# A change to a kernel

A Trainium2 kernel in raw Bass. Each change is traced through the code before it is run; then its result is given, and at the end why.

## The inputs

From the reference program:

~~~python
kernel_name = 'mk_seq_preln_d1_jaxref_r4_edf942'
_drawn_inputs = setup_inputs
def setup_inputs(seed: int=0):
    np.random.seed(seed)
    _w = jnp.asarray
    def _L0_attn_setup():
        import jax, jax.numpy as jnp
        import numpy as np
        import math
        B, S, D = (8, 512, 256)
        def _trunc_normal(key, shape, fan_in, fan_out):
            std = math.sqrt(2.0 / (fan_in + fan_out))
            return jax.random.truncated_normal(key, -3.0, 3.0, shape, jnp.float32) * std
        key = jax.random.key(seed)
        kx, kq, kk, kv, ko = jax.random.split(key, 5)
        return {'in_features': jax.random.normal(kx, (B, S, D), jnp.float32), 'Wq': _trunc_normal(kq, (D, D), D, D), 'Wk': _trunc_normal(kk, (D, D), D, D), 'Wv': _trunc_normal(kv, (D, D), D, D), 'Wo': _trunc_normal(ko, (D, D), D, D)}
    _L0_attn_in = _L0_attn_setup()
    def _L0_ffn_setup():
        import jax, jax.numpy as jnp
        import numpy as np
        E = 8
        D = 256
        H = 512
        TOP_K = 2
        key = jax.random.key(seed)
        k_x, k_g, k_w1, k_w2 = jax.random.split(key, 4)
        B, S = (4, 512)
        inp = {'input': jax.random.normal(k_x, (B, S, D), dtype=jnp.float32), 'Wg': jax.random.normal(k_g, (D, E), dtype=jnp.float32) * 0.02, 'W1': jax.random.normal(k_w1, (E, D, H), dtype=jnp.float32) * 0.02, 'b1': jnp.zeros((E, H), dtype=jnp.float32), 'W2': jax.random.normal(k_w2, (E, H, D), dtype=jnp.float32) * 0.02, 'b2': jnp.zeros((E, D), dtype=jnp.float32)}
        return inp
    _L0_ffn_in = _L0_ffn_setup()
    _d = {'L0_attn_in_features': _L0_attn_in['in_features'], 'L0_attn_Wq': _L0_attn_in['Wq'], 'L0_attn_Wk': _L0_attn_in['Wk'], 'L0_attn_Wv': _L0_attn_in['Wv'], 'L0_attn_Wo': _L0_attn_in['Wo'], 'L0_ffn_Wg': _L0_ffn_in['Wg'], 'L0_ffn_W1': _L0_ffn_in['W1'], 'L0_ffn_b1': _L0_ffn_in['b1'], 'L0_ffn_W2': _L0_ffn_in['W2'], 'L0_ffn_b2': _L0_ffn_in['b2']}
    _x0 = _d['L0_attn_in_features']
    _d['L0_attn_in_features'] = jax.random.normal(jax.random.fold_in(jax.random.key(seed), 1), (1, 4096, 256), dtype=_x0.dtype)
    del _x0
    return _d
def setup_inputs(seed=0):
    import zlib
    import numpy as np
    out = dict(_drawn_inputs(seed))
    spreads = {'L0_ffn_b1': (0.0, 0.365), 'L0_ffn_b2': (0.0, 0.1)}
    factors = {}
    for name, (base, spread) in spreads.items():
        noise = np.random.default_rng([zlib.crc32(name.encode()), seed]).standard_normal(out[name].shape)
        drawn = base * np.exp(spread * noise) if base else spread * noise
        out[name] = jnp.asarray(drawn.astype(out[name].dtype))
    for name, factor in factors.items():
        out[name] = (out[name] * factor).astype(out[name].dtype)
    return out
~~~

## The kernel

This version passes the check below. Parts that the changes do not touch are left out, as marked.

~~~python
from contextlib import ExitStack
import numpy as np
import concourse.bass as bass
from concourse import mybir
F32, F32R, I32, U32 = (mybir.dt.float32, mybir.dt.float32r, mybir.dt.int32, mybir.dt.uint32)
ALU, ACT, AX = mybir.AluOpType, mybir.ActivationFunctionType, mybir.AxisListType
P = 128
S, D, E, H = 4096, 256, 8, 512
DC, HC = D // P, H // P
QB = 512
NB = S // QB
TB = QB // P
NT = S // P
NP2 = NT // 2
SCALE = 1.0 / float(np.sqrt(D))
EPS = 1e-5
LOW = -3.0e38
REGION = S + P
ZERO_TILE = E * REGION
ROW = D + 4
C_TOK, C_E1, C_GD, C_G2 = D, D + 1, D + 2, D + 3
FT = 2 * S // P + E
# ... lines 23 to 28 stand in the diff
def moe_block(nc, x, wq, wk, wv, wo, wg, w1, b1, w2, b2, out):
    xg = nc.dram_tensor("xg_rows", (ZERO_TILE + P, ROW), F32, kind="Internal").ap()
    x_tiles = x[0].rearrange("(n p) d -> p n d", p=P)
    out_tiles = out.rearrange("(n p) d -> p n d", p=P)
    es = ExitStack()
    with es:
        def sb(name, shape, dt=F32, stack=es):
            return stack.enter_context(nc.sbuf_tensor(name, shape, dt))
        def sem(name):
            return es.enter_context(nc.semaphore(name))
        ident = sb("ident", [P, P])
        ones = sb("ones", [P, P])
        upper = sb("upper", [P, P])
        causal = sb("causal", [P, P])
        half_neg = sb("half_neg", [P, 2])
        iota_e = sb("iota_e", [P, E])
        lane = sb("lane", [P, 1])
        tok_ids = sb("tok_ids", [P, NT], I32)
        wg_sb = sb("wg_sb", [P, DC, E])
        cum = sb("cum", [P, E])
        pad_row = sb("pad_row", [P, ROW])
        tile_e = sb("tile_e", [P, FT])
        tab_rows = sb("tab_rows", [P, FT], I32)
# ... lines 52 to 62 left out
        v_hi, v_lo = (A(n, [P, NT, D], F32R) for n in ("v_hi", "v_lo"))
# ... lines 64 to 68 left out
        pt_hi, pt_lo = (A(n, [P, TB, P], F32R) for n in ("pt_hi", "pt_lo"))
# ... lines 70 to 100 left out
        B = lambda name, shape, dt=F32: sb(name, shape, dt, ff)
        w1_hi, w1_lo = (B(n, [P, E, DC, H], F32R) for n in ("w1_hi", "w1_lo"))
        w2_hi, w2_lo = (B(n, [P, E, HC, D], F32R) for n in ("w2_hi", "w2_lo"))
# ... lines 104 to 138 left out
        x2_ready, x2t_ps, x2t_sb, logits_ps = map(sem, ("x2_ready", "x2t_ps", "x2t_sb", "logits_ps"))
        top_chain, top_ready, hot_chain, hot_ready = map(sem, ("top_chain", "top_ready", "hot_chain", "hot_ready"))
        ex_ready, rank_ps, cum_ready, slot_chain, slots_ready = map(
            sem, ("ex_ready", "rank_ps", "cum_ready", "slot_chain", "slots_ready"))
# ... lines 143 to 146 left out
        w1_loaded = [sem(f"w1_loaded{e}") for e in range(E)]
        w2_loaded = [sem(f"w2_loaded{e}") for e in range(E)]
        fb_loaded, w1_hi_done, w2_hi_done, w1_done, w2_done = map(
            sem, ("fb_loaded", "w1_hi_done", "w2_hi_done", "w1_done", "w2_done"))
# ... lines 151 to 157 left out
        def over_blocks(eng, body):
            body(0)
            with eng.Fori(1, NB - 1) as qb:
                body(qb)
            body(NB - 1)
        def over_chunks(eng, qb, body):
            if isinstance(qb, int) and qb == 0:
                return
            with eng.Fori(0, qb) as kc:
                body(kc)
        def has_next(qb):
            return not (isinstance(qb, int) and qb == NB - 1)
        def tile(qb, j):
            return qb * TB + j
        def routed(qb, j, back):
            if isinstance(qb, int):
                t = tile(qb, j) - back
                return (t if t >= 0 else None), t % TB
            return tile(qb, j) - back, (j - back) % TB
        def apart(eng):
            eng.nop(nofuse=True)
        def word_registers(eng):
            return [eng.alloc_register(f"{w}_word_{eng.engine.name}") for w in ("last", "next")]
# ... lines 181 to 194 left out
        def _(sp):
            for n, w in enumerate((wq, wk, wv, wo)):
# ... lines 197 to 215 left out
            def load_ffn_first():
                sp.wait_ge(scores_saved, chunk0(NB, 0))
                for e in range(E):
                    sp.dma_start(w1_lo[:, e].bitcast(F32), w1[e].rearrange("(c p) n -> p c n", p=P)
                                 ).then_inc(w1_loaded[e], 16)
# ... lines 221 to 226 left out
            def body(qb):
                nxt = has_next(qb)
                if nxt:
                    load_pair(qb + 1, 0)
                    load_pair(qb + 1, 1)
                for j in range(TB):
                    t1, j1 = routed(qb, j, 1)
                    if nxt and j in (1, 2):
                        store_xt(qb + 1, j - 1)
                    if not nxt and j == TB - 1:
                        load_ffn_first()
                    if t1 is not None:
                        store_x1(t1, j1)
                    if nxt or j < TB - 1:
                        load_residual(tile(qb, j) + 1, (j + 1) % TB)
            over_blocks(sp, body)
            for i, e in enumerate(W2_ORDER):
                sp.wait_ge(pv_done, chunk0(NB - 1, TB - 1) + i + 1)
                sp.dma_start(w2_lo[:, e].bitcast(F32), w2[e].rearrange("(c p) n -> p c n", p=P)
                             ).then_inc(w2_loaded[e], 16)
            store_x1(NT - 1, TB - 1)
# ... lines 248 to 253 left out
            for k in range(4):
                sp.wait_ge(scattered[k], 32 * (NT // 4))
            for k in range(2):
                sp.wait_ge(added[k], 16)
                sp.wait_ge(x1_stored[k], 16 * (NT // 2))
# ... lines 259 to 267 left out
            with sp.Fori(1, FT // FU) as r:
# ... lines 269 to 273 left out
        def _(pe):
# ... lines 275 to 313 left out
            def values(nb, k):
# ... lines 315 to 318 left out
                elif not (isinstance(nb, int) and nb == 0):
# ... lines 320 to 336 left out
            def queries_rest(nb):
# ... lines 338 to 341 left out
                for m, bank in enumerate((ps_x, ps_v)):
# ... lines 343 to 354 left out
            def transpose_probs(n, blocks):
                pe.wait_ge(probs_ready, n + 1)
                for b in range(blocks):
# ... lines 358 to 361 left out
                    elif b == 1:
# ... lines 363 to 366 left out
                        pe.wait_ge(pt_done, 2 * n + (1 if blocks > 2 else 2))
                    if b == 2:
                        pe.wait_ge(pt_done, 2 * n + 2)
                    ins = three(ps_o[:, j % 2], [((pt_hi[:, b], pt_lo[:, b]),
                                                  (v_hi[:, v0 + b] if isinstance(v0, int) else
                                                   v_hi[:, bass.ds(v0 + b, 1), :].rearrange("p a d -> p (a d)"),
                                                   v_lo[:, v0 + b] if isinstance(v0, int) else
                                                   v_lo[:, bass.ds(v0 + b, 1), :].rearrange("p a d -> p (a d)")))],
                                start=first and b == 0, stop=b == blocks - 1, check=False)
                ins.then_inc(pv_done, 1)
            def transpose_x2(t, j):
                pe.wait_ge(x2_ready, t + 1)
                for c in range(DC):
                    ins = nc.tensor.transpose(ps_r[:, c * P:(c + 1) * P], rows[:, j, c * P:(c + 1) * P], ident[:])
                ins.then_inc(x2t_ps, 1)
            def logits(t):
                pe.wait_ge(x2t_sb, t + 1)
                for c in range(DC):
                    ins = nc.tensor.matmul(ps_r[:, D:D + E], x2t[:, c], wg_sb[:, c], start=(c == 0), stop=(c == DC - 1))
                ins.then_inc(logits_ps, 1)
            def rank(t):
                pe.wait_ge(hot_ready, t + 1)
# ... lines 389 to 400 stand in the diff
                if t5 is not None:
# ... lines 402 to 410 stand in the diff
            values(0, 0)
            transpose_pair(0, 1)
            values(0, 1)
            queries_first(0)
            queries_rest(0)
            pe.wait_ge(q_done, 1)
            scores(0, 0, 0, P)
            def body(qb):
                nxt = has_next(qb)
                for j in range(TB):
                    t, n0, n1 = tile(qb, j), chunk0(qb, j), chunk0(qb, j) + qb + 1
                    if nxt and j == 2:
                        values(qb + 1, 0)
                        transpose_pair(qb + 1, 1)
                    if nxt and j == 3:
                        values(qb + 1, 1)
                    routing(qb, j)
                    if nxt and j == 1:
                        transpose_pair(qb + 1, 0)
                    transpose_probs(n0, j + 1)
                    if j < TB - 1:
                        pe.wait_ge(q_done, 2 * qb + 2)
                        scores(n1, j + 1, qb * QB, (j + 2) * P)
                    elif nxt:
                        pe.wait_ge(q_done, 2 * (qb + 1) + 1)
                        scores(n1, 0, (qb + 1) * QB, P)
                        scores(n1 + 1, 0, qb * QB, QB)
                    pe.wait_ge(v_done, 2 * (qb + 1))
                    if not (isinstance(t, int) and t < 2):
                        pe.wait_ge(x1_done, t - 1)
                    weigh_values(n0, j, j + 1, qb * TB, True)
                    def chunk(kc):
                        transpose_probs(n0 + 1 + kc, TB)
                        if j < TB - 1:
                            scores(n1 + 1 + kc, j + 1, kc * QB, QB)
# ... lines 446 to 459 stand in the diff
            def transpose_rows(t, u, early):
                pe.wait_ge(xf_loaded[u], 16 * (t // FU + 1) if isinstance(t, int) else 16 * early)
                if not (isinstance(t, int) and t < 2):
                    pe.wait_ge(fx_done, t - 1)
                for c in range(DC):
                    ins = nc.tensor.transpose(ps[:, 2 + u % 2, c * P:(c + 1) * P], xf[:, u, c * P:(c + 1) * P], ident[:])
                ins.then_inc(fx_ps, 1)
            def up(t, u, e):
                pe.wait_ge(fx_done, t + 1)
                if not (isinstance(t, int) and t < 2):
                    pe.wait_ge(h_done, t - 1)
                w = lambda m, c: m[:, bass.ds(e, 1), c, :].rearrange("p a n -> p (a n)")
                three(ps[:, u % 2, :], [((fx_hi[:, u % 2, c], fx_lo[:, u % 2, c]), (w(w1_hi, c), w(w1_lo, c)))
                                        for c in range(DC)]).then_inc(h_ps, 1)
            def down(t, u, e):
                pe.wait_ge(ht_done, t + 1)
                if not (isinstance(t, int) and t < 2):
                    pe.wait_ge(y_biased, t - 1)
                w = lambda m, c: m[:, bass.ds(e, 1), c, :].rearrange("p a n -> p (a n)")
                three(ps[:, 6 + u % 2, 0:D], [((ht_hi[:, u % 2, c], ht_lo[:, u % 2, c]), (w(w2_hi, c), w(w2_lo, c)))
                                              for c in range(HC)]).then_inc(y_ps, 1)
            def transpose_h(t, u):
# ... lines 482 to 488 left out
            pe.wait_ge(w1_done, E)
            def turn(t, u, r):
# ... lines 491 to 493 left out
                if not (isinstance(t, int) and t < 2):
                    if isinstance(t, int) and t == 2:
                        pe.wait_ge(w2_done, E)
# ... lines 497 to 505 left out
            with pe.Fori(1, FT // FU - 1) as r:
# ... lines 507 to 517 left out
        def _(act):
# ... lines 519 to 525 left out
            def xs_high(nb, k):
# ... lines 527 to 531 left out
                elif not (isinstance(nb, int) and nb == 0):
# ... lines 533 to 562 left out
            def routing(qb, j):
                t2, _ = routed(qb, j, 2)
                if t2 is not None and (not isinstance(t2, int) or t2 < NT):
                    act.wait_ge(x2t_ps, t2 + 1)
                    if not (isinstance(t2, int) and t2 == 0):
                        act.wait_ge(logits_ps, t2)
                    copy(x2t[:].rearrange("p c n -> p (c n)"), ps_r[:, 0:D]).then_inc(x2t_sb, 1)
            def gate_exp(qb, j):
                t3, j3 = routed(qb, j, 3)
                if t3 is not None and (not isinstance(t3, int) or t3 < NT):
                    act.wait_ge(top_ready, t3 + 1)
                    k = j3 % 2
                    if not (isinstance(t3, int) and t3 < 2):
                        act.wait_ge(row_ready, t3 - 1)
                    nc.scalar.activation(ex[:, k:k + 1], top[:, k, 0:1], ACT.Exp, bias=top[:, k, 1:2],
                                         scale=-1.0).then_inc(ex_ready, 1)
# ... lines 579 to 591 left out
            def weights_high(hi, raw_at, loaded, done, e):
                act.wait_ge(loaded[e], 16)
                copy(hi[:, e].rearrange("p c n -> p (c n)"), raw_at[:, e].bitcast(F32).rearrange("p c n -> p (c n)")
                     ).then_inc(done, 1)
            def body(qb):
                nxt = has_next(qb)
                for j in range(TB):
                    n0 = chunk0(qb, j)
                    pt_high(n0, j + 1)
                    routing(qb, j)
                    if nxt and j == 1:
                        xs_high(qb + 1, 0)
                    if nxt and j == 2:
                        v_high(qb + 1, 0)
                        xs_high(qb + 1, 1)
                    if nxt and j == 3:
                        v_high(qb + 1, 1)
                    def chunk(kc):
                        exps(n0 + 1 + kc, j, s_sb[:, j % 2, bass.ds(kc * QB, QB)], QB, bass.ds(kc, 1))
                        pt_high(n0 + 1 + kc, TB)
                    if nxt or j < TB - 1:
                        over_chunks(act, qb, chunk)
                    else:
# ... lines 615 to 621 stand in the diff
                        diagonal_exps(qb + 1, 0)
                    if nxt and j == 2:
# ... lines 624 to 639 stand in the diff
            def fx_high(t, u):
                act.wait_ge(fx_ps, t + 1)
                if not (isinstance(t, int) and t < 2):
                    act.wait_ge(h_ps, t - 1)
                copy(fx_hi[:, u % 2].rearrange("p c n -> p (c n)"), ps[:, 2 + u % 2, 0:D]).then_inc(fx_hi_done, 1)
            def ht_high(t, u):
                act.wait_ge(ht_ps, t + 1)
                if not (isinstance(t, int) and t < 2):
                    act.wait_ge(y_ps, t - 1)
                nc.scalar.activation(ht_hi[:, u % 2].rearrange("p c n -> p (c n)"), ps[:, 4 + u % 2, :], ACT.Relu
                                     ).then_inc(ht_hi_done, 1)
            def y_gated(t, u, half):
                act.wait_ge(y_biased, t + 1)
                act.wait_ge(gate_ready, t + 1)
                if not (isinstance(t, int) and t < 2):
                    act.wait_ge(added[u % 2], 16 * (half + 1))
                nc.scalar.activation(y_sb[:, u % 2], y_b[:, u % 2], ACT.Copy, scale=gate[:, u:u + 1]).then_inc(y_done, 1)
            fx_high(0, 0)
            def turn(t, u, r):
                if not (isinstance(t, int) and t == FT - 1):
                    fx_high(t + 1, (u + 1) % FU)
                ht_high(t, u)
# ... lines 662 to 665 left out
            with act.Fori(1, FT // FU - 1) as r:
# ... lines 667 to 673 left out
        def _(dve):
# ... lines 675 to 718 left out
            def save_diagonal(n, qb, j):
                dve.wait_ge(scores_ps, n + 1)
                if not (isinstance(n, int) and n <= 1):
                    dve.wait_ge(probs_ready, chunk0(qb, j - 1) if j else chunk0(qb - 1, TB - 1))
                m = run_max[:, j % 2:j % 2 + 1]
                if j:
                    V.tensor_scalar(s_diag[:, j % 2, 0:j * P], ps_s[:, 0:j * P], 1.0, LOW, ALU.mult,
                                    ALU.max, accum_out=m).then_inc(diag_part, 1)
                    dve.wait_ge(diag_part, qb * (TB - 1) + j)
# ... lines 728 to 768 left out
            def x2_normalise(t, j, turn4):
                k = j % 2
                dve.wait_ge(rstd2_ready, t + 1)
                if not (isinstance(t, int) and t < 4):
                    dve.wait_ge(scattered[j], 32 * turn4)
                V.tensor_scalar(rows[:, j, 0:D], x1[:, k], mv2[:, k, 0:1], rstd2[:, k, 1:2], ALU.subtract, ALU.mult
                                ).then_inc(x2_ready, 1)
            def choose(t, j):
                k = j % 2
                dve.wait_ge(logits_ps, t + 1)
                if not (isinstance(t, int) and t < 2):
                    dve.wait_ge(hot_ready, t - 1)
                apart(dve)
                V.max(top[:, k], ps_r[:, D:D + E]).then_inc(top_chain, 1)
                dve.wait_ge(top_chain, t + 1)
                apart(dve)
                V.max_index(top_i[:, k], top[:, k], ps_r[:, D:D + E]).then_inc(top_ready, 1)
            def slots(t, j):
                k = j % 2
                dve.wait_ge(rank_ps, t + 1)
                dve.wait_ge(ex_ready, t + 1)
                if not (isinstance(t, int) and t < 2):
                    dve.wait_ge(row_ready, t - 1)
                for c in range(2):
                    V.tensor_tensor_reduce(junk[:, c], ps_r[:, D + 16:D + 16 + E], hot[:, k, c], 1.0, 0.0, ALU.mult,
                                           ALU.add, slot_f[:, k, c:c + 1])
                V.tensor_scalar(den[:, 0:1], ex[:, k:k + 1], 1.0, None, ALU.add).then_inc(slot_chain, 1)
                dve.wait_ge(slot_chain, t + 1)
                V.reciprocal(den[:, 1 + k:2 + k], den[:, 0:1]).then_inc(slots_ready, 1)
            def routing(qb, j):
                t2, _ = routed(qb, j, 2)
                t3, j3 = routed(qb, j, 3)
                t4, j4 = routed(qb, j, 4)
                live = lambda t: t is not None and (not isinstance(t, int) or t < NT)
                if live(t2) and live(t3):
                    dve.wait_ge(x2t_sb, t2 + 1)
                if live(t3):
                    choose(t3, j3)
                if t4 is not None:
                    slots(t4, j4)
            def t1_half(qb, j):
                return 2 * qb + (j - 1) // 2 + 1
            x_statistics(0, 0)
            x_normalise(0, 0)
            dve.wait_ge(wstage_hi, 2)
            low(wb_lo[:].rearrange("p c n -> p (c n)"), ps_x[:], wb_hi[:].rearrange("p c n -> p (c n)")
                ).then_inc(wstage_sb, 1)
            x_statistics(0, 1)
            xs_low(0, 0)
            x_normalise(0, 1)
            v_low(0, 0)
            xs_low(0, 1)
            v_low(0, 1)
            q_low_first(0)
            q_low_rest(0)
            dve.wait_ge(consts_ready, 1)
            save_diagonal(0, 0, 0)
            negate_max(0, 0, 1)
            def weights_low(lo, hi, hi_done, done, i, e):
                dve.wait_ge(hi_done, i + 1)
                flat = lambda m: m[:, e].rearrange("p c n -> p (c n)")
                V.tensor_tensor(flat(lo), flat(lo).bitcast(F32), flat(hi).bitcast(F32), ALU.subtract).then_inc(done, 1)
            def body(qb):
                nxt = has_next(qb)
                for j in range(TB):
                    t, n0, n1 = tile(qb, j), chunk0(qb, j), chunk0(qb, j) + qb + 1
                    t1, j1 = routed(qb, j, 1)
                    pt_low(n0, j + 1)
                    if j < TB - 1:
                        save_diagonal(n1, qb, j + 1)
                    elif nxt:
                        save_diagonal(n1, qb + 1, 0)
                        save_scores(n1 + 1, 0, qb * QB)
                    if nxt and j == 0:
                        x_statistics(qb + 1, 0)
                    if nxt and j == 1:
                        xs_low(qb + 1, 0)
                    if nxt and j == 2:
                        v_low(qb + 1, 0)
                        xs_low(qb + 1, 1)
                    if nxt and j == 3:
                        v_low(qb + 1, 1)
                    def chunk(kc):
                        pt_low(n0 + 1 + kc, TB)
                        if j < TB - 1:
                            save_scores(n1 + 1 + kc, j + 1, kc * QB)
                        elif nxt:
                            save_scores(n1 + 2 + kc, 0, kc * QB)
                    if not (isinstance(qb, int) and qb == 0):
                        chunk(0)
                    routing(qb, j)
                    if not (isinstance(qb, int) and qb < 2):
                        chunk(1)
                    if t1 is not None:
                        attention_out(t1, j1, n0, t1_half(qb, j))
                    if nxt and j == 1:
                        x_normalise(qb + 1, 1)
# ... lines 866 to 872 stand in the diff
                    if j < TB - 1:
# ... lines 874 to 880 stand in the diff
                        x_statistics(qb + 1, 1)
                    if nxt and j == 2:
                        q_low_first(qb + 1)
                    if nxt and j == 3:
                        q_low_rest(qb + 1)
            body(0)
            body(1)
            body(2)
            with dve.Fori(3, NB - 1) as qb:
# ... lines 890 to 904 stand in the diff
                ins.then_inc(tab_chain, 1)
                dve.wait_ge(tab_chain, link_n[0])
            dve.wait_ge(counts_ps, 1)
            V.tensor_copy(pad_slot[:], ps_s[:, 0:E]).then_inc(pads_ready, 1)
            link(V.scalar_tensor_tensor(cnt[:, 0], iota_e[:], -float(REGION), ps_s[:, 0:E], ALU.mult, ALU.add))
            link(V.tensor_scalar(cnt[:, 1], cnt[:, 0], 1.0 / P, (P - 1.0) / P - 127.5 / 256, ALU.mult, ALU.add))
            link(V.tensor_copy(cnt_i[:], cnt[:, 1]))
            link(V.tensor_copy(cnt[:, 2], cnt_i[:]))
            link(V.tensor_tensor_scan(cnt[:, 3], ones[:, 0:E], cnt[:, 2], 0.0, ALU.mult, ALU.add))
            over_t = lambda ap: ap[:, None, :].to_broadcast([P, FT, E])
            link(V.tensor_tensor(past[:], iota_t[:, :, None].to_broadcast([P, FT, E]), over_t(cnt[:, 3]), ALU.is_ge))
            V.tensor_reduce(tmpf[:, 0, :], past[:], AX.X, ALU.add)
            link(V.tensor_scalar(cnt[:, 1], cnt[:, 2], -float(P), float(REGION), ALU.mult, ALU.add))
            V.tensor_tensor(past_tiles[:], past[:], over_t(cnt[:, 2]), ALU.mult)
            link(V.tensor_tensor(past[:], past[:], over_t(cnt[:, 1]), ALU.mult))
            link(V.tensor_reduce(tmpf[:, 1, :], past[:], AX.X, ALU.add))
            link(V.scalar_tensor_tensor(tmpf[:, 1, :], iota_t[:], float(P), tmpf[:, 1, :], ALU.mult, ALU.add))
            V.tensor_scalar(tile_e[:], tmpf[:, 0, :], E - 1.0, None, ALU.min)
            link(V.tensor_scalar(tmpf[:, 1, :], tmpf[:, 1, :], float(ZERO_TILE), None, ALU.min))
            V.tensor_copy(tab_rows[:], tmpf[:, 1, :]).then_inc(tab_ready, 1)
            link(V.tensor_tensor(digit[:], digit[:], tile_e[:].rearrange("p (r u) -> p r u", u=FU), ALU.mult))
            link(V.tensor_reduce(cnt_w[:], digit[:], AX.X, ALU.add))
            V.tensor_copy(tab_words[:], cnt_w[:]).then_inc(tab_ready, 1)
            V.tensor_reduce(tmpf[:, 1, :], past_tiles[:], AX.X, ALU.add)
            link(V.tensor_scalar(tmpf[:, 0, :], tmpf[:, 0, :], float(E), float(FT), ALU.is_ge, ALU.mult))
            link(V.tensor_tensor(tmpf[:, 1, :], tmpf[:, 0, :], tmpf[:, 1, :], ALU.add))
            link(V.tensor_tensor(tmpf[:, 1, :], tmpf[:, 1, :], iota_t[:], ALU.min))
            V.tensor_copy(fence[:], tmpf[:, 1, :]).then_inc(tab_ready, 1)
            def add_b1(t, u, e):
                dve.wait_ge(h_ps, t + 1)
                if not (isinstance(t, int) and t < 2):
                    dve.wait_ge(ht_ps, t - 1)
                V.tensor_tensor(h_sb[:, u % 2], ps[:, u % 2, :],
                                b1_sb[:, bass.ds(e, 1), :].rearrange("p a n -> p (a n)"), ALU.add).then_inc(h_done, 1)
            def fx_low(t, u):
                dve.wait_ge(fx_hi_done, t + 1)
                low(fx_lo[:, u % 2].rearrange("p c n -> p (c n)"), ps[:, 2 + u % 2, 0:D],
                    fx_hi[:, u % 2].rearrange("p c n -> p (c n)")).then_inc(fx_done, 1)
            def ht_low(t, u):
                dve.wait_ge(ht_hi_done, t + 1)
                V.scalar_tensor_tensor(ht_lo[:, u % 2].rearrange("p c n -> p (c n)"), ps[:, 4 + u % 2, :], 0.0,
                                       ht_hi[:, u % 2].rearrange("p c n -> p (c n)").bitcast(F32), ALU.max,
                                       ALU.subtract).then_inc(ht_done, 1)
            def add_b2(t, u, e):
                dve.wait_ge(y_ps, t + 1)
                if not (isinstance(t, int) and t < 2):
# ... lines 951 to 957 stand in the diff
            dve.wait_ge(fb_loaded, 32)
            def turn(t, u):
                add_b1(t, u, expert(words, u))
                if not (isinstance(t, int) and t == FT - 1):
                    fx_low(t + 1, (u + 1) % FU)
                if not (isinstance(t, int) and t < 2):
                    add_b2(t - 2, (u - 2) % FU, expert(words, u - 2))
                ht_low(t, u)
            regs = word_registers(dve)
            load_word(dve, regs, 0)
            dve.reg_mov(regs[0], regs[1])
            words = next_words(dve, regs)
            load_word(dve, regs, 1)
            for u in range(FU):
                turn(u, u)
            with dve.Fori(1, FT // FU - 1) as r:
                words = next_words(dve, regs)
                for u in range(FU):
                    turn(r * FU + u, u)
                    if u == FU // 2:
                        load_word(dve, regs, r + 1)
            words = next_words(dve, regs)
# ... lines 980 to 984 left out
        def _(pool):
# ... lines 986 to 1010 left out
            link(G.iota(tok_ids[:], pattern=[[P, NT]], base=0, channel_multiplier=1))
# ... lines 1012 to 1032 left out
            def x1_rsqrt(t, j):
                k = j % 2
                pool.wait_ge(x1_stats, t + 1)
                if not (isinstance(t, int) and t < 2):
                    pool.wait_ge(x2_ready, t - 1)
                G.tensor_tensor(rstd2[:, k, 1:2], rstd2[:, k, 0:1], half_neg[:, 0:1], ALU.pow).then_inc(rstd2_ready, 1)
            def one_hots(t, j):
                k = j % 2
                pool.wait_ge(top_ready, t + 1)
                if not (isinstance(t, int) and t == 0):
                    add_choices(t - 1)
                if not (isinstance(t, int) and t < 2):
                    pool.wait_ge(slots_ready, t - 1)
                apart(pool)
                G.tensor_copy(top_f[:, k], top_i[:, k, 0:2]).then_inc(hot_chain, 1)
                pool.wait_ge(hot_chain, 3 * t + 1)
                apart(pool)
                G.tensor_copy(rows[:, j, C_E1:C_E1 + 1], top_f[:, k, 0:1])
                for c in range(2):
                    G.tensor_scalar(hot[:, k, c], iota_e[:], top_f[:, k, c:c + 1], None, ALU.is_equal
                                    ).then_inc(hot_chain, 1)
                pool.wait_ge(hot_chain, 3 * t + 3)
                G.tensor_tensor(mask[:], hot[:, k, 0], hot[:, k, 1], ALU.add).then_inc(hot_ready, 1)
# ... lines 1056 to 1060 left out
            def prepare_row(t, j):
                k = j % 2
                pool.wait_ge(slots_ready, t + 1)
                apart(pool)
                G.tensor_tensor(rows[:, j, C_G2:C_G2 + 1], ex[:, k:k + 1], den[:, 1 + k:2 + k], ALU.mult
                                ).then_inc(row_chain, 1)
                G.tensor_copy(slot_i[:, j], slot_f[:, k])
                G.tensor_copy(rows[:, j, C_TOK:C_TOK + 1].bitcast(I32), tok_ids[:, bass.ds(t, 1)])
                pool.wait_ge(row_chain, t + 1)
                apart(pool)
                G.tensor_scalar(rows[:, j, C_GD:C_GD + 1], rows[:, j, C_G2:C_G2 + 1], -2.0, 1.0, ALU.mult, ALU.add
                                ).then_inc(row_ready, 1)
            def scatter(t, j):
                pool.wait_ge(row_ready, t + 1)
                apart(pool)
                for c in range(2):
                    G.indirect_dma_start(out=xg, out_offset=bass.IndirectOffsetOnAxis(ap=slot_i[:, j, c:c + 1].bitcast(U32), axis=0),
                                         in_=rows[:, j, :], in_offset=None).then_inc(scattered[j], 16)
            def body(qb):
                nxt = has_next(qb)
                for j in range(TB):
                    if nxt and j < 2:
                        x_rsqrt(qb + 1, j)
                    t1, j1 = routed(qb, j, 1)
                    t3, j3 = routed(qb, j, 3)
                    t4, j4 = routed(qb, j, 4)
                    if t3 is not None:
                        one_hots(t3, j3)
                    if t1 is not None:
                        x1_rsqrt(t1, j1)
                    if t4 is not None:
# ... lines 1092 to 1105 stand in the diff
            def read_columns(t, u, r):
                pool.wait_ge(xf_loaded[u], 16 * (r + 1))
                if not (isinstance(t, int) and t < FU):
                    pool.wait_ge(y_done, t - FU + 1)
                apart(pool)
                G.tensor_copy(dest[:, u:u + 1], xf[:, u, C_TOK:C_TOK + 1].bitcast(I32))
                G.tensor_copy(e_now[:, u:u + 1], tile_e[:, bass.ds(t, 1)]).then_inc(meta_chain, 1)
                pool.wait_ge(meta_chain, 3 * t + 1)
                apart(pool)
                G.tensor_scalar(gsel[:, u:u + 1], xf[:, u, C_E1:C_E1 + 1], e_now[:, u:u + 1], None, ALU.is_equal
                                ).then_inc(meta_chain, 1)
                pool.wait_ge(meta_chain, 3 * t + 2)
                G.tensor_tensor(gsel[:, u:u + 1], gsel[:, u:u + 1], xf[:, u, C_GD:C_GD + 1], ALU.mult).then_inc(meta_chain, 1)
                pool.wait_ge(meta_chain, 3 * t + 3)
                G.tensor_tensor(gate[:, u:u + 1], gsel[:, u:u + 1], xf[:, u, C_G2:C_G2 + 1], ALU.add).then_inc(gate_ready, 1)
            def add_rows(t, u):
                pool.wait_ge(y_done, t + 1)
                pool.wait_ge(gate_ready, t + 1)
                before = pool.value_load(fence[0:1, bass.ds(t, 1)], min_val=0, max_val=FT)
                for k in range(2):
                    pool.wait_ge(added[k], ((before + (1 - k)) >> 1) * 16 + 16)
                apart(pool)
# ... lines 1128 to 1135 left out
            with pool.Fori(1, FT // FU) as r:
# ... lines 1137 to 1159 left out
~~~

## The check

Each version is built for the chip and then run in the instruction-level simulator with its race detector on. The run must end, and the outputs must be finite and agree with the reference within bounds. A version can fail by a data race, a semaphore race, a deadlock, NaN or inf, wrong values, a read of memory that it has not written, or a refusal by the build. The simulator fills memory that was never written with NaN and refuses most reads of bytes that still belong to an earlier tile. The race detector takes semaphore waits and drains, with what follows from them, as order. Queue order serves between TensorE's matmuls and transposes, except in the row-tile case below; on another engine it does not order a compute instruction's write after an earlier compute instruction's read, whatever the distance. It also counts as data races, when nothing orders them, two engines on one PSUM bank and 32-partition quadrant, reads included; two matmuls from different row tiles of one tiling mode into one bank and quadrant; and two Pool instructions in which different Q7 cores both read or both write the same 16 partitions, the cores being counted from each operand's start partition. A wait on an engine's compute instruction covers its earlier compute instructions. Most reads of SBUF or PSUM bytes last written under another tensor's name are refused, padding included.

## Change 1, to the kernel above

~~~diff
--- before.py
+++ after.py
@@ -23,6 +23,7 @@
 E_BITS = E.bit_length() - 1
 FU = 8
 W2_ORDER = (E - 1,) + tuple(range(E - 1))
+LAST_PARTS = ((0, 4), (4, 6), (6, NB - 1))
 OUT_ROWS = S + P
 def chunk0(qb, j):
     return 2 * qb * (qb + 1) + j * (qb + 1)
@@ -389,12 +390,12 @@
                 nc.tensor.matmul(ps_r[:, D + 16:D + 16 + E], upper[:], mask[:], start=True, stop=False)
                 nc.tensor.matmul(ps_r[:, D + 16:D + 16 + E], ones[:], cum[:], start=False, stop=True
                                  ).then_inc(rank_ps, 1)
-            def routing(qb, j):
+            def routing(qb, j, last=NT - 1):
                 t2, j2 = routed(qb, j, 2)
                 t3, _ = routed(qb, j, 3)
                 t4, _ = routed(qb, j, 4)
                 t5, _ = routed(qb, j, 5)
-                if t3 is not None and (not isinstance(t3, int) or t3 < NT):
+                if t3 is not None:
                     pe.wait_ge(x2t_sb, t3 + 1)
                 if t4 is not None:
                     pe.wait_ge(top_ready, t4 + 1)
@@ -402,9 +403,9 @@
                     pe.wait_ge(slots_ready, t5 + 1)
                 if t4 is not None:
                     rank(t4)
-                if t3 is not None and (not isinstance(t3, int) or t3 < NT):
+                if t3 is not None:
                     logits(t3)
-                if t2 is not None and (not isinstance(t2, int) or t2 < NT):
+                if t2 is not None and (not isinstance(t2, int) or t2 <= last):
                     transpose_x2(t2, j2)
             pe.wait_ge(wstage_sb, 3)
             transpose_pair(0, 0)
@@ -446,14 +447,27 @@
                         elif nxt:
                             scores(n1 + 2 + kc, 0, kc * QB, QB)
                         weigh_values(n0 + 1 + kc, j, TB, kc * TB, False)
-                    over_chunks(pe, qb, chunk)
+                    if nxt or j < TB - 1:
+                        over_chunks(pe, qb, chunk)
+                    else:
+                        for step, (kc0, kc1) in enumerate(LAST_PARTS):
+                            with pe.Fori(kc0, kc1) as kc:
+                                chunk(kc)
+                            if step < 2:
+                                routing(NB, step, NT - 2)
                     if nxt and j == 2:
                         queries_first(qb + 1)
                     if nxt and j == 3:
                         queries_rest(qb + 1)
             over_blocks(pe, body)
-            for j in range(4):
-                routing(NB, j)
+            pe.wait_ge(top_ready, NT - 1)
+            pe.wait_ge(slots_ready, NT - 2)
+            rank(NT - 2)
+            pe.wait_ge(slots_ready, NT - 1)
+            transpose_x2(NT - 1, TB - 1)
+            logits(NT - 1)
+            pe.wait_ge(top_ready, NT)
+            rank(NT - 1)
             nc.tensor.matmul(ps_s[:, 0:E], ones[:], mask[:], start=True, stop=False)
             nc.tensor.matmul(ps_s[:, 0:E], ones[:], cum[:], start=False, stop=True).then_inc(counts_ps, 1)
             pe.wait_ge(tab_ready, 2)
@@ -615,7 +629,13 @@
                         for kc in range(NB - 1):
                             exps(n0 + 1 + kc, j, s_sb[:, j % 2, kc * QB:(kc + 1) * QB], QB, slice(kc, kc + 1))
                             weights_high(w1_hi, w1_lo, w1_loaded, w1_hi_done, kc)
+                            if kc == LAST_PARTS[1][0]:
+                                routing(NB, 0)
                             pt_high(n0 + 1 + kc, TB)
+                            if kc == LAST_PARTS[0][1] - 2:
+                                gate_exp(qb, j)
+                            if kc == LAST_PARTS[1][1] - 1:
+                                gate_exp(NB, 0)
                     if j < TB - 1:
                         diagonal_exps(qb, j + 1)
                     elif nxt:
@@ -624,16 +644,17 @@
                         q_high_first(qb + 1)
                     if nxt and j == 3:
                         q_high_rest(qb + 1)
-                    gate_exp(qb, j)
+                    if nxt or j < TB - 1:
+                        gate_exp(qb, j)
             over_blocks(act, body)
-            for j in range(4):
-                routing(NB, j)
-                if j < 3:
-                    gate_exp(NB, j)
-                if j == 0:
-                    weights_high(w1_hi, w1_lo, w1_loaded, w1_hi_done, E - 1)
-                for e in W2_ORDER[2 * j:2 * j + 2]:
-                    weights_high(w2_hi, w2_lo, w2_loaded, w2_hi_done, e)
+            gate_exp(NB, 1)
+            weights_high(w1_hi, w1_lo, w1_loaded, w1_hi_done, E - 1)
+            routing(NB, 1)
+            for e in W2_ORDER[:2]:
+                weights_high(w2_hi, w2_lo, w2_loaded, w2_hi_done, e)
+            gate_exp(NB, 2)
+            for e in W2_ORDER[2:]:
+                weights_high(w2_hi, w2_lo, w2_loaded, w2_hi_done, e)
             act.wait_ge(pads_ready, 1)
             for e in range(E // 2, E):
                 pad(act, e)
@@ -866,7 +887,14 @@
                     if not nxt and j == TB - 1:
                         for kc in range(2, NB - 1):
                             chunk(kc)
-                            weights_low(w1_lo, w1_hi, w1_hi_done, w1_done, kc - 2, kc - 2)
+                            if kc == 2:
+                                x2_normalise(t1, j1, qb)
+                            if kc == LAST_PARTS[1][0]:
+                                routing(NB, 0)
+                            if kc == LAST_PARTS[2][0]:
+                                routing(NB, 1)
+                            else:
+                                weights_low(w1_lo, w1_hi, w1_hi_done, w1_done, kc - 2, kc - 2)
                     elif not (isinstance(qb, int) and qb <= 2):
                         with dve.Fori(2, qb) as kc:
                             chunk(kc)
@@ -874,7 +902,7 @@
                         negate_max(t + 1, j + 1, n1 + qb + 1)
                     elif nxt:
                         negate_max(t + 1, 0, n1 + qb + 2)
-                    if t1 is not None:
+                    if t1 is not None and (nxt or j < TB - 1):
                         x2_normalise(t1, j1, qb if j >= 1 else qb - 1)
                     if nxt and j == 0:
                         x_normalise(qb + 1, 0)
@@ -890,15 +918,16 @@
                 body(qb)
             body(NB - 1)
             attention_out(NT - 1, TB - 1, chunk0(NB, 0), NT // 2)
+            slots(NT - 2, TB - 2)
             x2_normalise(NT - 1, TB - 1, NB - 1)
-            for j in range(4):
-                routing(NB, j)
-                if j == 0:
-                    for e in range(E - 3, E):
-                        weights_low(w1_lo, w1_hi, w1_hi_done, w1_done, e, e)
-                elif j < 3:
-                    for i in (2 * j - 2, 2 * j - 1):
-                        weights_low(w2_lo, w2_hi, w2_hi_done, w2_done, i, W2_ORDER[i])
+            for e in (E - 4, E - 3):
+                weights_low(w1_lo, w1_hi, w1_hi_done, w1_done, e, e)
+            dve.wait_ge(x2t_sb, NT)
+            choose(NT - 1, TB - 1)
+            for e in (E - 2, E - 1):
+                weights_low(w1_lo, w1_hi, w1_hi_done, w1_done, e, e)
+            weights_low(w2_lo, w2_hi, w2_hi_done, w2_done, 0, W2_ORDER[0])
+            slots(NT - 1, TB - 1)
             link_n = [0]
             def link(ins):
                 link_n[0] += 1
@@ -951,7 +980,7 @@
                     dve.wait_ge(y_done, t - 1)
                 V.tensor_tensor(y_b[:, u % 2], ps[:, 6 + u % 2, 0:D],
                                 b2_sb[:, bass.ds(e, 1), :].rearrange("p a n -> p (a n)"), ALU.add).then_inc(y_biased, 1)
-            for i in range(4, E):
+            for i in range(1, E):
                 if i == E - 2:
                     fx_low(0, 0)
                 weights_low(w2_lo, w2_hi, w2_hi_done, w2_done, i, W2_ORDER[i])
@@ -1092,14 +1121,17 @@
                         prepare_row(t4, j4)
                         scatter(t4, j4)
             over_blocks(pool, body)
-            x1_rsqrt(NT - 1, TB - 1)
-            for j in range(4):
-                t3, j3 = routed(NB, j, 3)
-                t4, j4 = routed(NB, j, 4)
-                if t3 < NT:
-                    one_hots(t3, j3)
-                prepare_row(t4, j4)
-                scatter(t4, j4)
+            one_hots(NT - 3, 1)
+            prepare_row(NT - 4, 0)
+            scatter(NT - 4, 0)
+            one_hots(NT - 2, 2)
+            x1_rsqrt(NT - 1, 3)
+            prepare_row(NT - 3, 1)
+            scatter(NT - 3, 1)
+            one_hots(NT - 1, 3)
+            for t in (NT - 2, NT - 1):
+                prepare_row(t, t % TB)
+                scatter(t, t % TB)
             for k in range(2):
                 pool.wait_ge(x1_stored[k], 16 * (NT // 2))
             pool.wait_ge(tab_ready, 3)
~~~

### Trace

**Step 1. The hunks.**
- Constants: `LAST_PARTS = ((0,4),(4,6),(6,7))`, as NB=8. Also TB=4, NT=32, E=8.
- PE `routing`: gains `last`, drops the `< NT` guards on t3, and limits transposes to `t2 <= last`. It touches ps_r, x2t_sb, top_ready and slots_ready.
- PE body, last block j=3: the chunk loop splits in three with `routing(NB, step, NT - 2)` after parts 0 and 1. The tail is written out by hand.
- ACT last block: `routing(NB,0)` at kc=4, `gate_exp(7,3)` at kc=2, `gate_exp(NB,0)` at kc=5. The tail becomes gate_exp(NB,1), w1 high 7, routing(NB,1), two w2 highs, gate_exp(NB,2), the other w2 highs.
- DVE last block: `x2_normalise(t1, j1, qb)` at kc=2, `routing(NB,0)` at kc=4, `routing(NB,1)` at kc=6 in place of a `weights_low`. The later x2_normalise is skipped there.
- DVE tail: slots(30), x2_normalise(31), w1 lows 4 and 5, a wait on x2t_sb, choose(31), w1 lows 6 and 7, w2 low 0, slots(31).
- w2 lows: the later loop now starts at 1.
- Pool tail: the same one_hots, x1_rsqrt, prepare_row and scatter calls in a new order.

**Step 2. PE routing by numbers.** Body (7,3): t2=29, t3=28, t4=27, so rank(27), logits(28), transpose_x2(29). After chunks 0..3, `routing(8,0,30)` has t2=30, t3=29, t4=28, t5=27. It waits x2t_sb≥30, top_ready≥29, slots_ready≥28, then issues rank(28), logits(29), transpose_x2(30,2). After chunks 4 and 5, `routing(8,1,30)` has t2=31 (skipped since 31>30), t3=30, t4=29, t5=28. It waits x2t_sb≥31, top_ready≥30, slots_ready≥29, then issues rank(29) and logits(30). The tail does rank(30), transpose_x2(31), logits(31), rank(31). Every tile has one rank, one logits and one transpose, so the counts are complete.

**Step 3. Can PE routing(8,0) be fed?** transpose_x2(30) waits `x2_ready, t + 1` = 31, from x2_normalise(30). DVE runs that at kc=2, after chunk(2). Chunk 2 needs PE transposes of kc=2, which PE issues before routing(8,0). x2_normalise(30) needs rstd2_ready≥31 from Pool x1_rsqrt(30) in body (7,3), behind one_hots(28), which needs top_ready≥29 from choose(28) in DVE routing(7,3), after chunk(0). It also needs scattered[2]≥32*7=224: tiles 2,6,...,26 are seven tiles of 32 each, and the old argument for j=3 was also qb=7. This part is live.

**Step 4. Does the ps_r bank collide around routing(8,0)?** rank(28) writes after slots_ready≥28 (slots(27) read done), top_ready≥29 (choose(28) read done) and x2t_sb≥30 (ACT copy of tile 29 done). ACT at kc=4 copies tile 30 after x2t_ps≥31, the last of PE's three writes. The Trainium skill's PSUM page counts any two engines on one bank and quadrant as a collision, so DVE must stay off during that copy: its routing(NB,0) has t2=30 and waits `dve.wait_ge(x2t_sb, t2 + 1)` = 31, which is that copy's increment. PE returns to ps_r only with top_ready≥30 and slots_ready≥29. The bank is ordered here.

**Step 5. gate_exp placement.** gate_exp(7,3) has t3=28 and waits top_ready≥29 and row_ready≥27; choose(28) does not depend on ACT's kc=2. slots(28) needs ex_ready≥29, provided at kc=2, before DVE's kc=4. gate_exp(NB,0) has t3=29 and waits top_ready≥30, given by choose(29) at DVE kc=4, and row_ready≥28, given by Pool prepare_row(27) in body (7,3). ACT at kc=5 has already done pt_high for kc=5, so DVE chunk 5 is not held up either.

**Step 6. DVE routing(NB,1) at kc=6.** The loop is `range(2, NB - 1)` = 2..6, and `LAST_PARTS[2][0]` is 6, so it is reached. `routed(8,1,2)` takes the integer path: tile = 8*4+1 = 33, less 2 is 31. t3=30 and t4=29. DVE's `routing` is not altered by the diff and reads:

`if live(t2) and live(t3): dve.wait_ge(x2t_sb, t2 + 1)`

`live(31)` is 31 < 32, true; `live(30)` is true. DVE therefore waits x2t_sb≥32 at this point.

**Step 7. Who brings x2t_sb to 32?** ACT's `routing` increments it once per t2: body gives tiles 0..29, routing(NB,0) gives the 31st, routing(NB,1) in ACT's tail the 32nd. That last one first waits `x2t_ps, t2 + 1` = 32, from PE's `transpose_x2(NT - 1, TB - 1)`, now in PE's tail. That transpose waits x2_ready≥32. The 32nd x2_ready comes from DVE's `x2_normalise(NT - 1, TB - 1, NB - 1)`, which stands after `body(NB - 1)` in DVE's own stream, behind the very wait of step 6. In the former code x2_normalise(31) preceded routing(NB,1), so the same wait could be met; the move inverts that.

**Step 8. Is there any other way out?** Could a second increment of x2t_sb make up the count? Waits everywhere use t+1 against it, so extra increments would break the numbering, and none is printed. PE gives no help either: its tail first waits `top_ready, NT - 1` = 31, from choose(30), which sits inside the blocked DVE routing(NB,1). ACT's tail also blocks at gate_exp(NB,1), t3=30, top_ready≥31. Thus DVE waits for itself directly through x2_ready, and a second cycle runs through top_ready. Neither depends on timing.

**Step 9. Remaining places, briefly.** DVE lows: w1 0..3 at kc=2..5, 4..7 in the tail, w2 0 then 1..7; eight each, with w1_hi_done following ACT's order 0..7 and w2_hi_done following W2_ORDER. DVE's tail has choose(31) and slots(30), slots(31), completing those counts. Pool's one_hots(30) waits top_ready≥31 and is stuck with the rest. Pool's new order puts prepare_row(28) after one_hots(29), and slots_ready≥29 comes from DVE kc=4, so it closes. No new operand or tile appears, so space and legality stay as they were.

**Step 10. Weighing.** Accesses ahead of kc=6 are ordered by the lines in steps 3 to 5, so no earlier race is forecast. The wait x2t_sb≥32 inside DVE's last block needs an x2_normalise that DVE issues later, on every schedule. The forecast is a deadlock in block 7, j=3, at kc=6.

Verdict before the run: it deadlocks (chance of passing: 3 in 100).

### Result

The version deadlocked.

~~~text
DeadlockException: Deadlock detected!
simulate(): machine quiescent with 5 timeline(s) still parked — deadlock:
  Core 0: DVE waits for ACT, ACT waits for DVE.
  The program has branches, so an instruction said to be still to come may never run.
  Core 0: DVE is stuck at I-7044 (EventSemaphore, just before kernel.py:803): x2t_sb (Sem141) is 31 and must be >= 32. ACT I-4906 (TensorCopy, kernel.py:583) would add 1, but comes 4 instructions after I-4900, where ACT is stuck.
  Core 0: ACT is stuck at I-4900 (EventSemaphore, just before kernel.py:591): top_ready (Sem144) is 30 and must be >= 31. DVE I-7049 (MaxIndex, kernel.py:806) would add 1, but comes 4 instructions after I-7044, where DVE is stuck; 1 more instruction would add to it.
  Core 0: PE is stuck at I-2319 (EventSemaphore, just before kernel.py:390): top_ready (Sem144) is 30 and must be >= 31. DVE I-7049 (MaxIndex, kernel.py:806) would add 1, but comes 4 instructions after I-7044, where DVE is stuck; 1 more instruction would add to it.
  Core 0: SP is stuck at I-236 (DMACopy, kernel.py:215): x1_done (Sem134) is 31 and must be >= 32. DVE I-7066 (TensorScalarPtr, kernel.py:781) would add 1, but comes 16 instructions after I-7044, where DVE is stuck.
  Core 0: PL is stuck at I-8327 (EventSemaphore, just before kernel.py:1088): top_ready (Sem144) is 30 and must be >= 31. DVE I-7049 (MaxIndex, kernel.py:806) would add 1, but comes 4 instructions after I-7044, where DVE is stuck; 1 more instruction would add to it.
~~~

## Trying a fix

Steps 6 and 7 found this fault: DVE I-7044 is the x2t_sb ≥ 32 wait in `routing(NB, 1)`. The repair must keep choose(30) and slots(29) there without that wait; transpose_x2(31) cannot start before both, so no tile 31 copy threatens their bank.

~~~diff
--- before.py
+++ after.py
@@ -893,5 +893,6 @@
                                 routing(NB, 0)
                             if kc == LAST_PARTS[2][0]:
-                                routing(NB, 1)
+                                choose(NT - 2, TB - 2)
+                                slots(NT - 3, TB - 3)
                             else:
                                 weights_low(w1_lo, w1_hi, w1_hi_done, w1_done, kc - 2, kc - 2)
~~~

choose(30) needs logits_ps 31 and slots(29) needs rank_ps 30 and ex_ready 30, all issued before DVE's kc=6 point depends on them. PE's tail waits top_ready 31 and slots_ready 31 before transposing tile 31, so the bank stays ordered. The tail then closes through one_hots(30), gate_exp(30), slots(30) and x2_normalise(31). The remaining risk is a hidden fault in that never executed tail or in left-out waits; it weighs lightly. Chance of passing: 88 in 100.

The patched version passed the check.

The run confirms that the patched version ends with outputs within bounds; it was not run on a chip. The patch cures the fault: it removes only the wait, since `choose(NT - 2, TB - 2)` and `slots(NT - 3, TB - 3)` are what `routing(NB, 1)` issued besides it. No overlap and no part of the change is given up. The guard in DVE's `routing` is another place to mend.

## Why change 1 failed

The rule comes from the code: a wait cannot precede, on its own queue, the instruction it depends on. In the passing kernel x2_normalise of the last tile came before the tail's `routing(NB, j)` calls, so the same guard could be met there. A chip would hang too (not run); the hang page of the Trainium skill lists unsatisfiable semaphore waits as a cause.

The trace in hindsight. The forecast was right. Steps 6 and 7 decided it: the guard evaluated for `routing(NB, 1)`, and the producer found behind it on DVE. Step 8's second cycle through top_ready is the DVE–ACT pair that the message prints, and PE's stop agrees with it.

The recounts hold: 30 copies in the body and one in `routing(NB, 0)`, hence x2t_sb at 31; seven scatters for slot 2, hence 224. Pool's stop at top_ready confirms that part of step 9. With the patched version passing, no race or deadlock showed in the simulator at the places that steps 3 to 5 and 9 weigh.

To carry over. When a helper call is moved earlier on a queue, evaluate each of its guards for the new arguments, then follow every wait back to its producer and check that none now stands later on the same queue.
